# A change to a kernel

A Trainium2 kernel in Tile for eight cores. Each change is traced through the code before it is run; then its result is given, and at the end why.

## The inputs

From the reference program:

~~~python
kernel_name = 'mk_hybrid_d1_jaxref_r8_86414c'
~~~

The reference program's inputs, by name, type and shape, before any split over the cores:

~~~text
L0_attn_a_x: bfloat16 [4, 1024, 256]
L0_attn_a_q_w: bfloat16 [256, 256]
L0_attn_a_q_b: bfloat16 [256]
L0_attn_a_k_w: bfloat16 [256, 256]
L0_attn_a_k_b: bfloat16 [256]
L0_attn_a_v_w: bfloat16 [256, 256]
L0_attn_a_v_b: bfloat16 [256]
L0_attn_a_o_w: bfloat16 [256, 256]
L0_attn_a_o_b: bfloat16 [256]
L0_attn_b_Wq: bfloat16 [256, 256]
L0_attn_b_bq: bfloat16 [256]
L0_attn_b_Wk: bfloat16 [256, 256]
L0_attn_b_bk: bfloat16 [256]
L0_attn_b_Wv: bfloat16 [256, 256]
L0_attn_b_bv: bfloat16 [256]
L0_attn_b_Wo: bfloat16 [256, 256]
L0_attn_b_bo: bfloat16 [256]
L0_ffn_sw1: bfloat16 [2, 256, 176]
L0_ffn_sb1: bfloat16 [2, 176]
L0_ffn_sw2: bfloat16 [2, 176, 256]
L0_ffn_sb2: bfloat16 [2, 256]
L0_ffn_rw1: bfloat16 [32, 256, 176]
L0_ffn_rb1: bfloat16 [32, 176]
L0_ffn_rw2: bfloat16 [32, 176, 256]
L0_ffn_rb2: bfloat16 [32, 256]
L0_ffn_router_w: bfloat16 [256, 32]
L0_ffn_router_b: bfloat16 [32]
~~~

## The kernel

This version passes the check below.

~~~python
import numpy as np
import ml_dtypes
import concourse.bass as bass
import concourse.tile as tile
from concourse import mybir
BF = mybir.dt.bfloat16
F32 = mybir.dt.float32
AF = mybir.ActivationFunctionType
OP = mybir.AluOpType
AX = mybir.AxisListType
NT = 44
GROUPS = ((0,), (1,), (2,), (3,))
ORDER = tuple((L, g) for L in range(2) for g in range(len(GROUPS)))
NEG = -1.0e30
BIG = 3.0e38
def input_shard_spec():
    return {"L0_attn_a_x": (("core_a", "core_b"), None, None)}
class Slots:
    def __init__(self):
        self.t = 0
        self.work = {}
        self.ready = {}
        self.busy_m = False
        self.f_until = 0
        self.p_until = 0
        self.pool_until = 0
    def at(self, dt, ph, fn):
        self.work.setdefault(self.t + dt, {}).setdefault(ph, []).append(fn)
    def mark(self, key, dt):
        self.ready[key] = self.t + dt
    def ok(self, key):
        return self.ready.get(key, 1 << 30) <= self.t
    def drive(self, procs, until=1 << 30):
        idle = 0
        while (procs or self.work) and self.t < until:
            for p in list(procs):
                try:
                    next(p)
                except StopIteration:
                    procs.remove(p)
            cur = self.work.get(self.t, {})
            idle = 0 if cur else idle + 1
            assert idle < 100, "no progress"
            for ph in range(8):
                for fn in cur.get(ph, ()):
                    fn()
            self.work.pop(self.t, None)
            self.t += 1
def _consts():
    bf = ml_dtypes.bfloat16
    loc = np.arange(512)
    half, r = loc // 64, loc % 64
    kk = np.arange(128)
    maskb = np.where(kk[None, :] <= kk[:, None], 0.0, NEG).astype(np.float32)
    feac = np.zeros((2, 16, 4, 2, 128), np.float32)
    fear = np.zeros((2, 16, 512), np.float32)
    for c in range(2):
        own = 128 * half + 64 * c + r
        par = 128 * half + 64 * (1 - c) + r
        lim_own = half
        lim_par = half + (1 if c == 0 else 0)
        for s, (key, lim) in enumerate(((own, lim_own), (par, lim_par))):
            k4 = key.reshape(4, 128)
            feac[c, 0, :, s, :] = (k4 // 256) * 256
            feac[c, 1, :, s, :] = k4 % 256
            for i in range(1, 9):
                feac[c, 1 + i, :, s, :] = lim.reshape(4, 128) == i
        fear[c, 0] = -((own // 256) * 256)
        fear[c, 1] = -(own % 256)
        for i in range(1, 9):
            fear[c, 1 + i] = np.where(half < i, NEG, 0.0)
    fsel = np.zeros((16, 2, 2, 128), np.float32)
    for hh in range(4):
        for f in range(10):
            for L in range(2):
                if f >= 2:
                    fsel[f, L, :, 32 * hh + 19 + f] = 1.0
                elif L == 0:
                    fsel[f, L, 0, 32 * hh + 16 + f] = 1.0
                    fsel[f, L, 1, 32 * hh + 18 + f] = 1.0
    cst = np.zeros((128, 4), np.float32)
    for hh in range(4):
        cst[32 * hh + 18 : 32 * hh + 21, 0] = 1.0
        cst[32 * hh + 16 : 32 * hh + 18, 1] = 1.0
        cst[32 * hh + 20, 2] = 1.0
    ident = np.eye(128, dtype=np.float32)
    bsel = np.zeros((128, 2, 128), np.float32)
    for p in range(128):
        bsel[p, p // 64, 32 * ((p % 64) // 16) + p % 16] = 1.0
    sel = np.zeros((128, 128), np.float32)
    for p in range(128):
        sel[p // 4, p] = 1.0
    return dict(
        maskqk=maskb.astype(bf),
        maskkq=np.ascontiguousarray(maskb.T).astype(bf),
        feac=feac.reshape(2, 16, 1024).astype(bf),
        fear=fear.astype(bf),
        fsel=fsel.reshape(16, 512).astype(bf),
        cst=cst,
        ident=ident.astype(bf),
        sel=sel.astype(bf),
        bsel=bsel.reshape(128, 256).astype(bf),
    )
def kernel(tc, ins, outs):
    nc = tc.nc
    out = outs[0]
    K = _consts()
    dr = {k: nc.inline_tensor(v, name="cst_" + k) for k, v in K.items()}
    pid_sp = nc.sync.partition_id()
    c_sp = pid_sp % 2
    pid_v = nc.vector.partition_id()
    from contextlib import ExitStack
    with ExitStack() as st:
        W = st.enter_context(tc.sbuf_pool(name="w", bufs=1))
        P = st.enter_context(tc.sbuf_pool(name="p", bufs=1))
        WK = st.enter_context(tc.sbuf_pool(name="wk", bufs=2))
        HP = st.enter_context(tc.sbuf_pool(name="hp", bufs=8))
        PS = st.enter_context(tc.psum_pool(name="ps", bufs=2))
        PM = st.enter_context(tc.psum_pool(name="pm", bufs=2))
        PE2 = st.enter_context(tc.psum_pool(name="pe2", bufs=2))
        PY = st.enter_context(tc.psum_pool(name="py", bufs=1))
        PO = st.enter_context(tc.psum_pool(name="po", bufs=1))
        def ps(shape, dt=F32):
            return PS.tile(shape, dt, name="s", tag="s")
        xv = ins["L0_attn_a_x"][0].rearrange("(m h s r) d -> s h r m d", m=4, h=2, s=2, r=64)
        NG = range(len(GROUPS))
        n_of = [len(ms) for ms in GROUPS]
        xa = [P.tile([128, 4, 256], BF, name=f"xa{s}") for s in range(2)]
        xb = [[xa[s][:, GROUPS[g][0] : GROUPS[g][0] + n_of[g], :] for s in range(2)] for g in NG]
        def xload(m0, m1):
            for s in range(2):
                idx = c_sp if s == 0 else 1 - c_sp
                if m1 - m0 == 1:
                    nc.sync.dma_start(out=xa[s][:, m0, :], in_=xv[bass.ds(idx, 1), :, :, m0, :][0])
                    continue
                for h in range(2):
                    nc.sync.dma_start(
                        out=xa[s][64 * h : 64 * h + 64, m0:m1, :],
                        in_=xv[bass.ds(idx, 1), h, :, m0:m1, :][0],
                    )
        def const(name, shape, dt, dyn=False, eng=None):
            t = W.tile(shape, dt, name="k_" + name)
            src = dr[name][bass.ds(c_sp, 1), :, :][0] if dyn else dr[name][:, :]
            (eng or nc.sync).dma_start(out=t[:], in_=src)
            return t
        I = lambda n: ins["L0_" + n]
        def wload(name, eng, perm=False):
            t = W.tile([128, 2, 256], BF, name="raw_" + name)
            pat = "(p k) c -> p k c" if perm else "(k p) c -> p k c"
            eng.dma_start(out=t[:], in_=I(name)[:, :].rearrange(pat, p=128))
            return t
        def bcast_load(ap, n, name):
            t = W.tile([128, n], BF, name=name)
            nc.sync.dma_start(out=t[:], in_=ap.unsqueeze(0).broadcast_to([128, n]))
            return t
        pads = {}
        for n in ("WCa", "WRa", "WCb", "WRb"):
            pads[n] = W.tile([128, 2, 4, 4, 32], BF, name=n)
        feac = W.tile([128, 1024], BF, name="feac")
        fear = W.tile([128, 512], BF, name="fear")
        fsel = W.tile([128, 512], BF, name="fsel")
        for t in (fsel, feac, fear):
            nc.vector.memset(t[:], 0.0)
        raw = {}
        warm = W.tile([128, 4], F32, name="warm")
        xload(0, 1)
        ident = const("ident", [128, 128], BF, eng=nc.scalar)
        for n in ("attn_a_q_w", "attn_a_k_w", "attn_a_v_w"):
            raw[n] = wload(n, nc.scalar)
        cst = const("cst", [128, 4], F32)
        bsel = const("bsel", [128, 256], BF)
        bb = W.tile([128, 4, 2], BF, name="bb")
        for i, n in enumerate(("attn_a_q_b", "attn_a_k_b", "attn_b_bk", "attn_b_bq")):
            nc.sync.dma_start(out=bb[:, i, :], in_=I(n)[:].rearrange("(k p) -> p k", p=128))
        nc.sync.dma_start(out=fsel[0:16, :], in_=dr["fsel"][:, :])
        nc.sync.dma_start(out=feac[0:16, :], in_=dr["feac"][bass.ds(c_sp, 1), :, :][0])
        nc.sync.dma_start(out=fear[0:16, :], in_=dr["fear"][bass.ds(c_sp, 1), :, :][0])
        nhalf = W.tile([128, 4], F32, name="nhalf")
        nc.gpsimd.memset(nhalf[:], -0.5)
        for n in ("WCa", "WRa"):
            nc.gpsimd.memset(pads[n][:], 0.0)
        nc.vector.memset(warm[:], 0.0)
        nc.scalar.activation(warm[:], warm[:], AF.Exp)
        maskqk = const("maskqk", [128, 128], BF)
        xload(1, 4)
        biasp = W.tile([128, 4, 4], F32, name="biasp")
        def mkbias():
            bp = ps([128, 2, 4, 2])
            for gg in range(2):
                nc.tensor.matmul(
                    bp[:, gg], bsel[:, 128 * gg : 128 * gg + 128], bb[:].rearrange("p i k -> p (i k)"),
                    start=(gg == 0), stop=True, skip_group_check=True,
                )
            bo = biasp[:].rearrange("p i (k gg) -> p gg i k", gg=2)
            for i, (sc, col) in enumerate(((0.25, 0), (1.0, 1), (0.25, 2), (1.0, 3))):
                nc.vector.tensor_scalar(
                    out=bo[:, :, i], in0=bp[:, :, i], scalar1=sc, scalar2=cst[:, col : col + 1], op0=OP.mult, op1=OP.add
                )
        maskkq = const("maskkq", [128, 128], BF)
        raw["attn_a_o_w"] = wload("attn_a_o_w", nc.sync)
        rw = W.tile([128, 2, 32], BF, name="rw")
        nc.sync.dma_start(out=rw[:], in_=I("ffn_router_w")[:, :].rearrange("(p k) c -> p k c", p=128))
        sel = const("sel", [128, 128], BF)
        vbc = W.tile([128, 2, 2], BF, name="vbc")
        for i, n in enumerate(("attn_a_v_b", "attn_b_bv")):
            nc.sync.dma_start(out=vbc[:, i, :], in_=I(n)[:].rearrange("(k p) -> p k", p=128))
        obb = [bcast_load(I("attn_a_o_b")[:], 256, "oba"), bcast_load(I("attn_b_bo")[:], 256, "obb")]
        W1 = W.tile([128, 2, 32, 176], BF, name="W1")
        W1f = W1[:].rearrange("p k e h -> p k (e h)")
        def W1R(t):
            return 128, lambda k: W1f[:, k, t : t + 44 * 127 + 1 : 44]
        W1s = W.tile([128, 2, 2, 176], BF, name="W1s")
        W2 = W.tile([128, NT, 256], BF, name="W2")
        W2s = W.tile([128, 3, 256], BF, name="W2s")
        B2 = W.tile([34, 256], BF, name="B2")
        nc.sync.dma_start(out=W1s[:], in_=I("ffn_sw1")[:, :, :].rearrange("e (p k) h -> p e k h", p=128))
        nc.sync.dma_start(out=W2s[:, 0:2, :], in_=I("ffn_sw2")[:, 0:128, :].rearrange("e p d -> p e d"))
        for e in range(2):
            nc.sync.dma_start(out=W2s[48 * e : 48 * e + 48, 2, :], in_=I("ffn_sw2")[e, 128:176, :])
        w0s = W.tile([128, 2, 176], BF, name="w0s")
        w0r = W.tile([128, 32], BF, name="w0r")
        w0 = W.tile([128, 32, 176], BF, name="w0")
        nc.sync.dma_start(out=w0s[:], in_=I("ffn_sw1")[:, 0, :].unsqueeze(0).broadcast_to([128, 2, 176]))
        nc.sync.dma_start(out=w0r[:], in_=I("ffn_router_w")[0, :].unsqueeze(0).broadcast_to([128, 32]))
        nc.sync.dma_start(out=B2[0:32, :], in_=I("ffn_rb2")[:, :])
        nc.sync.dma_start(out=B2[32:34, :], in_=I("ffn_sb2")[:, :])
        W1r = W.tile([128, 32, 2, 176], BF, name="W1r")
        for q in range(4):
            nc.sync.dma_start(
                out=W1r[:, 8 * q : 8 * q + 8, :, :].rearrange("p e k h -> p e (k h)"),
                in_=I("ffn_rw1")[8 * q : 8 * q + 8, :, :].rearrange("e (p k) h -> p e (k h)", p=128),
            )
            nc.sync.dma_start(
                out=w0[:, 8 * q : 8 * q + 8, :],
                in_=I("ffn_rw1")[8 * q : 8 * q + 8, 0, :].unsqueeze(0).broadcast_to([128, 8, 176]),
            )
        w2v = I("ffn_rw2")[:, :, :].rearrange("e h d -> (e h) d").rearrange("(p t) d -> p t d", t=NT)
        for tq in range(4):
            nc.sync.dma_start(out=W2[:, 11 * tq : 11 * tq + 11, :], in_=w2v[:, 11 * tq : 11 * tq + 11, :])
        for n in ("attn_b_Wq", "attn_b_Wk", "attn_b_Wv"):
            raw[n] = wload(n, nc.sync, perm=True)
        raw["attn_b_Wo"] = wload("attn_b_Wo", nc.sync)
        def transpose_w(n, perm=True):
            tps = ps([128, 2, 256], BF)
            for k in range(2):
                for o in range(2):
                    src = raw[n][:, o, k::2] if perm else raw[n][:, o, 128 * k : 128 * k + 128]
                    nc.tensor.transpose(tps[:, k, 128 * o : 128 * o + 128], src, ident[:])
            return tps
        def padded(src, scale, name, eng):
            t = pads[name]
            if name[2] == "b":
                nc.gpsimd.memset(t[:], 0.0)
            if eng is nc.scalar:
                for k in range(2):
                    nc.scalar.activation(
                        t[:, k, :, :, 0:16].rearrange("p g h d -> p (g h) d"),
                        src[:, k, :].rearrange("p (c d) -> p c d", d=16), AF.Copy, scale=scale,
                    )
                return t
            for k in range(2):
                (eng or nc.vector).tensor_scalar(
                    out=t[:, k, :, :, 0:16].rearrange("p g h d -> p (g h) d"),
                    in0=src[:, k, :].rearrange("p (c d) -> p c d", d=16),
                    scalar1=scale, scalar2=None, op0=OP.mult,
                )
            return t
        def plain(src, name):
            t = W.tile([128, 2, 256], BF, name=name)
            nc.scalar.copy(t[:], src[:])
            return t
        WC, WR, WV, WO = [None, None], [None, None], [None, None], [None, None]
        eps = 1e-5
        S = Slots()
        def ln_a(tiles):
            n = len(tiles)
            mv = WK.tile([128, n, 2], F32, name=f"mv{n}", bufs=3)
            for i, t in enumerate(tiles):
                bs = WK.tile([128, 6], F32, name="bs")
                nc.vector.bn_stats(out=bs[:], in_=t)
                nc.vector.bn_aggr(out=mv[:, i, :], in_=bs[:])
            rs = WK.tile([128, n], F32, name=f"rs{n}", bufs=3)
            nc.gpsimd.tensor_scalar(out=rs[:], in0=mv[:, :, 1], scalar1=eps, scalar2=0.0, op0=OP.add, op1=OP.add)
            nc.gpsimd.tensor_tensor(out=rs[:], in0=rs[:], in1=nhalf[:, 0:n], op=OP.pow)
            return mv, rs
        def ln_b(tiles, mvrs, one=False):
            mv, rs = mvrs
            xns = []
            for i, t in enumerate(tiles):
                xn = WK.tile([128, 256], BF, name="xn", bufs=6)
                nc.vector.tensor_scalar(
                    out=xn[:], in0=t, scalar1=mv[:, i, 0:1], scalar2=rs[:, i : i + 1],
                    op0=OP.subtract, op1=OP.mult,
                )
                if one:
                    nc.vector.memset(xn[:, 0:1], 1.0)
                xns.append(xn)
            return xns
        def ln_stats(tiles, one=False):
            return ln_b(tiles, ln_a(tiles), one)
        def fill(cnt):
            if S.f_until >= S.t + 5:
                return
            t = ps([128, 512])
            for _ in range(cnt):
                nc.tensor.matmul(t[:], ident[:], feac[:, 0:512], start=True, stop=True, skip_group_check=True)
        def ln_turn(xns, dst, copy=None):
            for i, xn in enumerate(xns):
                tp = ps([128, 2, 128], BF)
                for k in range(2):
                    nc.tensor.transpose(tp[:, k, :], xn[:, k::2], ident[:])
                (copy or nc.vector.tensor_copy)(dst[:, :, 128 * i : 128 * i + 128], tp[:])
        def ln_slots(tiles, dst, d, one=False):
            box = []
            S.at(0, 5, lambda: box.extend(ln_stats(tiles, one)))
            S.at(d, 5, lambda: ln_turn(box, dst))
        RT = [P.tile([128, 4, 4, 128], BF, name=f"RT{L}") for L in range(2)]
        CT = [P.tile([128, 4, 4, 2, 128], BF, name=f"CT{L}") for L in range(2)]
        V = [P.tile([128, 4, 2, 16, 17], BF, name=f"V{L}") for L in range(2)]
        NM = [P.tile([128, 4, 32], BF, name=f"NM{i}") for i in range(4)]
        nmi = [0]
        def proj_qd(L, g, qd, xO, xP):
            m0, n = GROUPS[g][0], n_of[g]
            crp = ps([128, 384])
            cpf = crp[:, 0:256]
            cp = cpf.rearrange("p (m s k) -> p m s k", m=n, s=2)
            rp = crp[:, 256:384]
            for k in range(2):
                for s, xs in enumerate((xO, xP)):
                    nc.tensor.matmul(
                        cp[:, :, s, :], WC[L][:, k, qd, :, :].rearrange("p h d -> p (h d)"), xs[:, k, :],
                        start=(k == 0 and s == 0), stop=(k == 1), skip_group_check=True,
                    )
            nc.tensor.matmul(
                cpf, fsel[:, 256 * L : 256 * L + 128], feac[:, 256 * m0 : 256 * (m0 + n)],
                start=False, stop=True, skip_group_check=True,
            )
            for k in range(2):
                nc.tensor.matmul(
                    rp, WR[L][:, k, qd, :, :].rearrange("p h d -> p (h d)"), xO[:, k, :],
                    start=False, stop=False, skip_group_check=True,
                )
            nc.tensor.matmul(
                rp, fsel[:, 256 * L + 128 : 256 * L + 256], fear[:, 128 * m0 : 128 * (m0 + n)], start=False, stop=True,
                skip_group_check=True,
            )
            nc.scalar.activation(
                CT[L][:, qd, m0 : m0 + n].rearrange("p m s k -> p (m s k)"), cpf,
                AF.Identity, bias=biasp[:, 2 * L, qd : qd + 1],
            )
            nc.scalar.activation(
                RT[L][:, qd, m0 : m0 + n, :].rearrange("p m q -> p (m q)"), rp,
                AF.Identity, bias=biasp[:, 2 * L + 1, qd : qd + 1],
            )
        def proj_v(L, g, i, xO, xP):
            m = GROUPS[g][i]
            vp = ps([128, 2, 256])
            for s, xs in enumerate((xO, xP)):
                for k in range(2):
                    nc.tensor.matmul(
                        vp[:, s, :], xs[:, k, 128 * i : 128 * i + 128], WV[L][:, k, :],
                        start=(s == 0 and k == 0), stop=(k == 1), skip_group_check=True,
                    )
            nc.scalar.copy(
                V[L][:, m, :, :, 0:16].rearrange("p s h d -> p (s h) d"),
                vp[:].rearrange("p s (h d) -> p (s h) d", d=16),
            )
        def project(L, g, xO, xP):
            for qd in range(4):
                S.at(0, 5, lambda qd=qd: proj_qd(L, g, qd, xO, xP))
                S.mark(("proj", L, g, qd), 1)
                S.p_until = S.t + 2
                yield
                if qd == 0:
                    for i in range(n_of[g]):
                        S.at(0, 5, lambda i=i: proj_v(L, g, i, xO, xP))
                        S.mark(("v", L, g), 1)
                        yield
        RM = {}
        mcount, ecount = [0], [0]
        def mbank():
            mcount[0] += 1
            if S.t >= S.f_until and mcount[0] % 3 == 0:
                return PY.tile([128, 512], F32, name="y", tag="y")
            return PM.tile([128, 512], F32, name="m", tag="m")
        def ebank():
            ecount[0] += 1
            if S.t >= S.f_until and S.t >= S.p_until and ecount[0] % 3 == 0:
                return ps([128, 512])
            return PE2.tile([128, 512], F32, name="e", tag="e")
        def max_pair(L, g, qd, m, ch, pair, box):
            nch = 1 if m < 2 else 2
            ncols = min(256 * (m + 1) - 512 * ch, 512)
            hs = (2 * pair, 2 * pair + 1)
            tiles = {}
            def mms():
                for hh in hs:
                    tiles[hh] = mbank()
                    nc.tensor.matmul(
                        tiles[hh][:, 0:ncols],
                        RT[L][32 * hh : 32 * hh + 32, qd, m, :],
                        CT[L][32 * hh : 32 * hh + 32, qd, 2 * ch : 2 * ch + ncols // 256].rearrange("p m s k -> p (m s k)"),
                        start=True, stop=True, skip_group_check=True,
                    )
            def red():
                if "mx" not in box:
                    box["mx"] = WK.tile([128, 4, nch], F32, name=f"mx{nch}", bufs=4)
                for hh in hs:
                    if ch == nch - 1:
                        nc.tensor.matmul(
                            tiles[hh][:, ncols - 256 : ncols - 128], ident[:], maskqk[:],
                            start=False, stop=True, skip_group_check=True,
                        )
                for hh in hs:
                    nc.vector.tensor_reduce(
                        out=box["mx"][:, hh, ch : ch + 1], in_=tiles[hh][:, 0:ncols], axis=AX.X, op=OP.max
                    )
            S.at(0, 0, mms)
            S.at(0, 1, red)
        def max_done(L, g, qd, i, box):
            m = GROUPS[g][i]
            def neg():
                nm = NM[nmi[0] % 4]
                nmi[0] += 1
                box["nm"] = nm
                mx = box["mx"]
                if m < 2:
                    nc.vector.tensor_scalar(
                        out=nm[:, :, 20], in0=mx[:, :, 0], scalar1=-1.0, scalar2=None, op0=OP.mult
                    )
                else:
                    nc.vector.tensor_reduce(out=nm[:, :, 20], in_=mx[:], axis=AX.X, op=OP.max, negate=True)
            def turn():
                if i == 0:
                    RM[L, g, qd] = WK.tile([128, 256], BF, name="rm", bufs=4)
                tp = ps([128, 128], BF)
                nc.tensor.transpose(tp[:], box["nm"][:].rearrange("p h d -> p (h d)"), ident[:])
                nc.vector.tensor_tensor(
                    out=RM[L, g, qd][:, 128 * i : 128 * i + 128], in0=RT[L][:, qd, m, :], in1=tp[:], op=OP.add
                )
            S.at(0, 1, neg)
            S.at(1, 5, turn)
        def proc_max():
            for L, g in ORDER:
                for qd in range(4):
                    while not S.ok(("proj", L, g, qd)):
                        S.busy_m = False
                        yield
                    S.busy_m = True
                    for i, m in enumerate(GROUPS[g]):
                        box = {}
                        nch = 1 if m < 2 else 2
                        for ch in range(nch):
                            for j in range(2):
                                max_pair(L, g, qd, m, ch, S.t % 2, box)
                                if ch == nch - 1 and j == 1:
                                    max_done(L, g, qd, i, box)
                                    if i == n_of[g] - 1:
                                        S.mark(("rm", L, g, qd), 2)
                                yield
            S.busy_m = False
        def exp_units(g):
            ms = GROUPS[g]
            units, cur, used = [], [], 0
            for km in range(ms[-1] + 1):
                i0 = next(i for i, m in enumerate(ms) if m >= km)
                nq = 128 * (len(ms) - i0)
                if used + 2 * nq > 512:
                    units.append(cur)
                    cur, used = [], 0
                cur.append((km, i0, nq, used))
                used += 2 * nq
            units.append(cur)
            return units
        def exp_pair(L, g, qd, unit, pair, ob):
            ms = GROUPS[g]
            hs = (2 * pair, 2 * pair + 1)
            total = unit[-1][3] + 2 * unit[-1][2]
            tiles, pts = {}, {}
            def mms():
                for hh in hs:
                    tiles[hh] = ebank()
                st = True
                for km, i0, nq, c0 in unit:
                    for s in range(2):
                        for hh in hs:
                            nc.tensor.matmul(
                                tiles[hh][:, c0 + s * nq : c0 + (s + 1) * nq],
                                CT[L][32 * hh : 32 * hh + 32, qd, km, s, :],
                                RM[L, g, qd][32 * hh : 32 * hh + 32, 128 * i0 : 128 * i0 + nq],
                                start=st, stop=True, skip_group_check=True,
                            )
                        st = False
            def ex():
                for km, i0, nq, c0 in unit:
                    if km in ms:
                        for hh in hs:
                            nc.tensor.matmul(
                                tiles[hh][:, c0 : c0 + 128], ident[:], maskkq[:], start=False, stop=True,
                                skip_group_check=True,
                            )
                for hh in hs:
                    pts[hh] = WK.tile([128, 512], BF, name=f"P{hh}", tag=f"P{hh}", bufs=3)
                    nc.scalar.activation(pts[hh][:, 0:total], tiles[hh][:, 0:total], AF.Exp)
            def pv():
                if not ob:
                    ob.append(PO.tile([128, 512], F32, name="o", tag="o"))
                    ob.append(True)
                for hh in hs:
                    h = 4 * qd + hh
                    for km, i0, nq, c0 in unit:
                        for i in range(i0, len(ms)):
                            for s in range(2):
                                c = c0 + s * nq + 128 * (i - i0)
                                nc.tensor.matmul(
                                    ob[0][:, 68 * i + 17 * hh : 68 * i + 17 * hh + 17], pts[hh][:, c : c + 128], V[L][:, km, s, h, :],
                                    start=ob[1], stop=True, skip_group_check=True,
                                )
                                ob[1] = False
            S.at(0, 0, mms)
            S.at(0, 1, ex)
            S.at(1, 3, pv)
        def norm(qd, ob, on, n):
            oq = ob[0][:, 0 : 68 * n].rearrange("p (i h d) -> p i h d", i=n, h=4)
            rec = WK.tile([128, n, 4, 1], F32, name=f"rec{n}")
            nc.vector.reciprocal(rec[:], oq[:, :, :, 16:17])
            nc.vector.tensor_tensor(
                out=on[:, :, 4 * qd : 4 * qd + 4, :], in0=oq[:, :, :, 0:16],
                in1=rec[:].broadcast_to([128, n, 4, 16]), op=OP.mult,
            )
        def out_turn(on, oTs, n):
            for i in range(n):
                tp = ps([128, 2, 128], BF)
                for k in range(2):
                    nc.tensor.transpose(
                        tp[:, k, :], on[:, i, 8 * k : 8 * k + 8, :].rearrange("p h d -> p (h d)"), ident[:]
                    )
                oT = WK.tile([128, 2, 128], BF, name="oT", bufs=4)
                nc.scalar.copy(oT[:], tp[:])
                oTs.append(oT)
        def out_proj(L, g, oTs):
            for i in range(n_of[g]):
                yp = ps([128, 256])
                for k in range(2):
                    nc.tensor.matmul(yp[:], oTs[i][:, k, :], WO[L][:, k, :], start=(k == 0), stop=(k == 1))
                nc.vector.tensor_tensor(out=X[g][:, i, :], in0=X[g][:, i, :], in1=yp[:], op=OP.add)
        def proc_exp():
            for L, g in ORDER:
                n = n_of[g]
                on = WK.tile([128, n, 16, 16], BF, name=f"on{n}")
                units = exp_units(g)
                for qd in range(4):
                    while not (S.ok(("rm", L, g, qd)) and S.ok(("v", L, g))):
                        yield
                    ob = []
                    for u in units:
                        for j in range(2):
                            exp_pair(L, g, qd, u, 1 - S.t % 2, ob)
                            if u is units[-1] and j == 1:
                                S.at(1, 3, lambda qd=qd, ob=ob, on=on, n=n: norm(qd, ob, on, n))
                                if qd == 3:
                                    oTs = []
                                    S.at(2, 1, lambda on=on, oTs=oTs, n=n: out_turn(on, oTs, n))
                                    S.at(2, 5, lambda L=L, g=g, oTs=oTs: out_proj(L, g, oTs))
                                    S.mark(("x", L, g), 2)
                            yield
        G = [P.tile([128, n_of[g], 34], BF, name=f"G{g}") for g in NG]
        def router(g, xT):
            n = n_of[g]
            lp = ps([128, n, 32])
            for i in range(n):
                for k in range(2):
                    nc.tensor.matmul(
                        lp[:, i, :], xT[:, k, 128 * i : 128 * i + 128], rw[:, k, :],
                        start=(i == 0 and k == 0), stop=(k == 1), skip_group_check=True,
                    )
            lg = WK.tile([128, n, 32], F32, name=f"lg{n}")
            nc.vector.tensor_copy(lg[:], lp[:])
            m8 = WK.tile([128, n, 8], F32, name=f"m8{n}")
            nmx = WK.tile([128, n], F32, name=f"nmx{n}")
            ex = WK.tile([128, n, 32], F32, name=f"ex{n}")
            sm = WK.tile([128, n], F32, name=f"sm{n}")
            for i in range(n):
                nc.vector.max(out=m8[:, i, :], in_=lg[:, i, :])
            nc.vector.tensor_scalar(out=nmx[:], in0=m8[:, :, 0], scalar1=-1.0, scalar2=None, op0=OP.mult)
            for i in range(n):
                nc.scalar.activation(ex[:, i, :], lg[:, i, :], AF.Exp, bias=nmx[:, i : i + 1])
                nc.vector.scalar_tensor_tensor(
                    out=ex[:, i, :], in0=lg[:, i, :], scalar=m8[:, i, 5:6], in1=ex[:, i, :],
                    op0=OP.is_ge, op1=OP.mult, accum_out=sm[:, i : i + 1],
                )
            nc.vector.reciprocal(sm[:], sm[:])
            for i in range(n):
                nc.vector.tensor_scalar(
                    out=G[g][:, i, 0:32], in0=ex[:, i, :], scalar1=sm[:, i : i + 1], scalar2=None, op0=OP.mult
                )
        GT, GB = {}, {}
        def gates(L, g):
            n = n_of[g]
            gp = ps([34, 128 * n], BF)
            for i in range(n):
                nc.tensor.transpose(gp[:, 128 * i : 128 * i + 128], G[g][:, i, :], ident[:])
            GT[L, g] = WK.tile([34, 128 * n], BF, name=f"gT{n}")
            nc.vector.tensor_copy(GT[L, g][:], gp[:])
        def gates2(L, g):
            n = n_of[g]
            gbp = ps([128, 128 * n])
            nc.tensor.matmul(gbp[:], sel[0:34, :], GT[L, g][:], start=True, stop=True)
            GB[L, g] = WK.tile([128, 128 * n], BF, name=f"gb{n}")
            nc.vector.tensor_copy(GB[L, g][:], gbp[:])
        def w1s(t):
            if t < 2:
                return 128, lambda k: W1s[:, t, k, 0:128]
            return 96, lambda k: W1x[:, k, :]
        def w2s(t):
            return (W2s[:, t, :], 128) if t < 2 else (W2s[0:96, 2, :], 96)
        def ffn(L, g, xT, xres, dst):
            fb = {}
            n = n_of[g]
            nq = 128 * n
            per = 4 // n
            jobs = [(lo, min(lo + per, 3), True) for lo in range(0, 3, per)]
            jobs += [(lo, lo + per, False) for lo in range(0, NT, per)]
            def yacc(i, lhsT, rhs):
                if "y" not in fb:
                    fb["y"] = PY.tile([128, n, 256], F32, name="y", tag="y")
                    fb["st"] = True
                nc.tensor.matmul(fb["y"][:, i, :], lhsT, rhs, start=fb["st"], stop=True, skip_group_check=True)
                fb["st"] = False
            def first(lo, hi, shared, hsb):
                hp = ps([128, per, nq])
                hs = HP.tile([128, per, nq], BF, name="hs", tag="hs")
                hsb.append(hs)
                w1f = w1s if shared else W1R
                for i, t in enumerate(range(lo, hi)):
                    kk, aps = w1f(t)
                    for k in range(2):
                        nc.tensor.matmul(
                            hp[0:kk, i, :], aps(k), xT[:, k, :],
                            start=(i == 0 and k == 0), stop=(k == 1), skip_group_check=True,
                        )
                if not shared:
                    nc.scalar.activation(hs[:], hp[:], AF.Relu)
                else:
                    full = min(hi, 2) - lo
                    if full > 0:
                        nc.scalar.activation(hs[:, 0:full, :], hp[:, 0:full, :], AF.Relu, scale=0.5)
                    if hi == 3:
                        nc.scalar.activation(hs[0:96, 2 - lo, :], hp[0:96, 2 - lo, :], AF.Relu, scale=0.5)
            def gate(hsb, eng):
                eng.tensor_tensor(
                    out=hsb[0][:], in0=hsb[0][:],
                    in1=GB[L, g][:].unsqueeze(1).broadcast_to([128, per, nq]), op=OP.mult,
                )
            def second(lo, hi, shared, hsb):
                for i, t in enumerate(range(lo, hi)):
                    w2, kk = w2s(t) if shared else (W2[:, t, :], 128)
                    for q in range(n):
                        yacc(q, hsb[0][0:kk, i, 128 * q : 128 * q + 128], w2)
            def bias2():
                for q in range(n):
                    yacc(q, GT[L, g][:, 128 * q : 128 * q + 128], B2[:, :])
            gslot = S.ready["gb", L, g]
            for j, (lo, hi, shared) in enumerate(jobs):
                hsb = []
                S.f_until = S.t + 5
                a = (lo, hi, shared, hsb)
                S.at(0, 2, lambda a=a: first(*a))
                if not shared:
                    eng = nc.vector if S.t < S.pool_until or (not S.busy_m and j % 3) else nc.gpsimd
                    S.at(max(0, gslot - S.t), 2, lambda hsb=hsb, eng=eng: gate(hsb, eng))
                    S.at(max(3, gslot + 2 - S.t), 4, lambda a=a: second(*a))
                else:
                    S.at(2, 4, lambda a=a: second(*a))
                if j == 4:
                    S.at(max(1, gslot - S.t), 4, bias2)
                if j == len(jobs) - 1:
                    def fin():
                        for q in range(n):
                            nc.vector.tensor_tensor(
                                out=dst[:, q, :], in0=xres[:, q, :], in1=fb["y"][:, q, :], op=OP.add
                            )
                    S.at(3, 4, fin)
                yield
        base = [None, None]
        def mkbase(L):
            if L == 0:
                WO[0] = plain(transpose_w("attn_a_o_w", perm=False), "WOa")
            else:
                WV[1], WO[1] = raw["attn_b_Wv"], raw["attn_b_Wo"]
            bp = ps([128, 256])
            for k in range(2):
                nc.tensor.matmul(
                    bp[:], vbc[:, L, k : k + 1].broadcast_to([128, 128]), WO[L][:, k, :], start=(k == 0), stop=(k == 1)
                )
            b_ = W.tile([128, 256], F32, name=f"base{L}")
            nc.vector.tensor_tensor(out=b_[:], in0=bp[:], in1=obb[L][:], op=OP.add)
            base[L] = b_
        X = [P.tile([128, n_of[g], 256], F32, name=f"X{g}") for g in NG]
        xO = [P.tile([128, 2, 128 * n_of[g]], BF, name=f"xO{g}") for g in NG]
        xP = [P.tile([128, 2, 128 * n_of[g]], BF, name=f"xP{g}") for g in NG]
        xF = [P.tile([128, 2, 128 * n_of[g]], BF, name=f"xF{g}") for g in NG]
        W1x = W.tile([128, 2, 96], BF, name="W1x")
        def late():
            for k in range(2):
                nc.gpsimd.tensor_tensor(out=rw[:, k, :], in0=rw[:, k, :], in1=w0r[:], op=OP.subtract)
                nc.gpsimd.tensor_tensor(out=W1s[:, :, k, :], in0=W1s[:, :, k, :], in1=w0s[:], op=OP.subtract)
            for e in range(2):
                nc.gpsimd.tensor_copy(W1x[:, :, 48 * e : 48 * e + 48], W1s[:, e, :, 128:176])
                nc.sync.dma_start(out=W1x[0:1, 0, 48 * e : 48 * e + 48], in_=I("ffn_sb1")[e, 128:176].unsqueeze(0))
            nc.sync.dma_start(out=rw[0:1, 0, :], in_=I("ffn_router_b")[:].unsqueeze(0))
            nc.sync.dma_start(out=W1s[0:1, :, 0, :], in_=I("ffn_sb1")[:, :].unsqueeze(0))
        def fold(q, k, eng):
            eng.tensor_tensor(
                out=W1[:, k, 4 * q : 4 * q + 4, :], in0=W1r[:, 4 * q : 4 * q + 4, k, :],
                in1=w0[:, 4 * q : 4 * q + 4, :], op=OP.subtract,
            )
            if k == 0:
                nc.sync.dma_start(
                    out=W1[0:1, 0, 4 * q : 4 * q + 4, :], in_=I("ffn_rb1")[4 * q : 4 * q + 4, :].unsqueeze(0)
                )
        def addbase(L, g):
            for mm in range(n_of[g]):
                nc.gpsimd.tensor_tensor(
                    out=X[g][:, mm, :], in0=(xb[g][0] if L == 0 else X[g])[:, mm, :], in1=base[L][:], op=OP.add
                )
        def exchange(g):
            with tc.collective(replica_groups=[list(range(8))], shared_outs=[ev[g][:]], sems=1) as cc:
                (recv,) = cc.sems
                cc.remote_dma_broadcast_einops(
                    ev[g][:], xO[g][:].rearrange("p k c -> p (k c)"), remote_sem=recv, repeat="R p f -> S p R f"
                )
                cc.wait_inc(recv, 16, acquire=[ev[g][:]])
            evq = ev[g][:].rearrange("p (b s) f -> p b s f", s=2)
            nc.vector.tensor_copy(
                xP[g][:].rearrange("p k c -> p (k c)"),
                evq[:, bass.ds(pid_v // 2, 1), bass.ds(1 - pid_v % 2, 1), :].rearrange("p a b f -> p (a b f)"),
            )
        ov = out[:, :, :].rearrange("b (m h c r) d -> b c h r m d", m=4, h=2, c=2, r=64)
        def output(g, yo):
            with tc.collective(replica_groups=[list(range(8))], shared_outs=[ev[g][:]], sems=1) as cc:
                (recv,) = cc.sems
                cc.remote_dma_broadcast_einops(
                    ev[g][:], yo[:].rearrange("p m c -> p (m c)"), remote_sem=recv, repeat="R p f -> S p R f"
                )
                cc.wait_inc(recv, 16, acquire=[ev[g][:]])
            for h in range(2):
                for c in range(2):
                    for i, m in enumerate(GROUPS[g]):
                        (nc.sync if c == 0 else nc.scalar).dma_start(
                            out=ov[:, c, h, :, m, :].rearrange("b r d -> r b d"),
                            in_=ev[g][64 * h : 64 * h + 64, c::2, 256 * i : 256 * i + 256],
                        )
        ev = [P.tile([128, 8, 256 * n_of[g]], BF, name=f"ev{g}") for g in NG]
        yo = [P.tile([128, n_of[g], 256], BF, name=f"yo{g}") for g in NG]
        def setup0():
            WC[0] = padded(transpose_w("attn_a_q_w"), 0.25, "WCa", None)
            WR[0] = padded(transpose_w("attn_a_k_w"), 1.0, "WRa", nc.scalar)
        def setup1():
            WV[0] = plain(transpose_w("attn_a_v_w"), "WVa")
        def padb():
            WC[1] = padded(raw["attn_b_Wk"], 0.25, "WCb", nc.gpsimd)
            WR[1] = padded(raw["attn_b_Wq"], 1.0, "WRb", nc.gpsimd)
        def xtiles(g):
            return [X[g][:, i, :] for i in range(n_of[g])]
        LNB = {}
        def proc_proj():
            def src(g, s):
                return [xb[g][s][:, i, :] for i in range(n_of[g])]
            def pre(g, stage):
                for s in range(2):
                    if stage == 0:
                        LNB[g, s] = ln_a(src(g, s))
                    elif stage == 1:
                        LNB[g, s] = ln_b(src(g, s), LNB[g, s])
                    else:
                        ln_turn(LNB[g, s], (xO, xP)[s][g], nc.scalar.copy if g == 0 and s else None)
            def begin():
                pre(0, 0)
                nc.gpsimd.memset(V[0][:, :, :, :, 16:17], 1.0)
                for t in NM:
                    nc.gpsimd.memset(t[:], 0.0)
                for t in G:
                    nc.gpsimd.memset(t[:, :, 32:34], 0.5)
                nc.gpsimd.memset(V[1][:, :, :, :, 16:17], 1.0)
                pre(0, 1)
                setup0()
                pre(0, 2)
                mkbias()
                setup1()
            S.at(0, 5, begin)
            for g in NG[1:]:
                for stage in range(3):
                    S.at((0, 2, 4, 6)[g] + stage, 5, lambda g=g, stage=stage: pre(g, stage))
            yield
            S.at(6, 5, lambda: mkbase(0))
            S.at(7, 6, lambda: [addbase(0, i) for i in NG])
            S.at(8, 6, late)
            pq = [(q, 0) for q in range(8)] + [(q, 1) for q in range(2)]
            for i, (q, k) in enumerate(pq):
                S.at(4 + i, 7, lambda q=q, k=k: fold(q, k, nc.gpsimd))
            for q in range(2, 8):
                S.at(8 + q, 7, lambda q=q: fold(q, 1, nc.vector))
            S.at(17, 7, padb)
            for g in NG:
                yield from project(0, g, xO[g], xP[g])
            S.at(0, 5, lambda: mkbase(1))
            yield
            for g in NG:
                while not S.ok(("xo", g)):
                    yield
                yield from project(1, g, xO[g], xP[g])
        def proc_ln():
            for L, g in ORDER:
                while not S.ok(("x", L, g)):
                    yield
                box = []
                S.at(0, 6, lambda g=g, box=box: box.append(ln_a(xtiles(g))))
                S.at(1, 1, lambda g=g, box=box: box.append(ln_b(xtiles(g), box[0], True)))
                S.at(1, 5, lambda g=g, box=box: (fill(6), ln_turn(box[1], xF[g])))
                S.at(2, 0, lambda: fill(2))
                S.at(2, 1, lambda g=g: router(g, xF[g]))
                S.at(3, 5, lambda L=L, g=g: gates(L, g))
                S.at(4, 1, lambda L=L, g=g: gates2(L, g))
                S.mark(("xf", L, g), 2)
                S.mark(("gb", L, g), 4)
        def proc_ffn():
            for L, g in ORDER:
                while not S.ok(("xf", L, g)):
                    yield
                yield from ffn(L, g, xF[g], X[g], X[g] if L == 0 else yo[g])
                if L == 0:
                    box = []
                    S.at(3, 5, lambda g=g, box=box: box.append(ln_a(xtiles(g))))
                    S.at(4, 1, lambda g=g, box=box: box.append(ln_b(xtiles(g), box[0])))
                    S.at(4, 5, lambda g=g, box=box: ln_turn(box[1], xO[g]))
                    S.at(4, 6, lambda g=g: exchange(g))
                    S.at(6, 6, lambda g=g: addbase(1, g))
                    S.mark(("xo", g), 9)
                    S.pool_until = S.t + 8
                else:
                    S.at(2, 6, lambda g=g: output(g, yo[g]))
        procs = [proc_max(), proc_exp(), proc_ln(), proc_ffn(), proc_proj()]
        with tc.manual_schedule(engines={mybir.EngineType.PE, mybir.EngineType.DVE, mybir.EngineType.Pool}):
            S.drive(procs, until=18)
        with tc.manual_schedule(engines={mybir.EngineType.PE}):
            S.drive(procs)
~~~

## The check

Each version is built for the chip and then run in the instruction-level simulator with its race detector on. The run must end, and the outputs must be finite and agree with the reference within bounds. A version can fail by a data race, a semaphore race, a deadlock, NaN or inf, wrong values, a read of memory that it has not written, or a refusal by the build. The simulator fills memory that was never written with NaN and refuses most reads of bytes that still belong to an earlier tile. Tile gives a tile its slot at its first write; tiles of one tag take their slots in the order in which the code first writes them, while other ready work may be reordered; a deadlock over slots is found when the kernel is built.

## Change 1, to the kernel above

~~~diff
--- before.py
+++ after.py
@@ -92,7 +92,7 @@
         sel[p // 4, p] = 1.0
     return dict(
         maskqk=maskb.astype(bf),
-        maskkq=np.ascontiguousarray(maskb.T).astype(bf),
+        keep=np.ascontiguousarray(np.where(maskb.T < 0, 0.0, BIG).astype(np.float32)).astype(bf),
         feac=feac.reshape(2, 16, 1024).astype(bf),
         fear=fear.astype(bf),
         fsel=fsel.reshape(16, 512).astype(bf),
@@ -196,7 +196,7 @@
                 nc.vector.tensor_scalar(
                     out=bo[:, :, i], in0=bp[:, :, i], scalar1=sc, scalar2=cst[:, col : col + 1], op0=OP.mult, op1=OP.add
                 )
-        maskkq = const("maskkq", [128, 128], BF)
+        keep = const("keep", [128, 128], BF)
         raw["attn_a_o_w"] = wload("attn_a_o_w", nc.sync)
         rw = W.tile([128, 2, 32], BF, name="rw")
         nc.sync.dma_start(out=rw[:], in_=I("ffn_router_w")[:, :].rearrange("(p k) c -> p k c", p=128))
@@ -235,11 +235,12 @@
                 in_=I("ffn_rw1")[8 * q : 8 * q + 8, 0, :].unsqueeze(0).broadcast_to([128, 8, 176]),
             )
         w2v = I("ffn_rw2")[:, :, :].rearrange("e h d -> (e h) d").rearrange("(p t) d -> p t d", t=NT)
-        for tq in range(4):
-            nc.sync.dma_start(out=W2[:, 11 * tq : 11 * tq + 11, :], in_=w2v[:, 11 * tq : 11 * tq + 11, :])
-        for n in ("attn_b_Wq", "attn_b_Wk", "attn_b_Wv"):
-            raw[n] = wload(n, nc.sync, perm=True)
-        raw["attn_b_Wo"] = wload("attn_b_Wo", nc.sync)
+        def load2():
+            for tq in range(4):
+                nc.sync.dma_start(out=W2[:, 11 * tq : 11 * tq + 11, :], in_=w2v[:, 11 * tq : 11 * tq + 11, :])
+            for n in ("attn_b_Wq", "attn_b_Wk", "attn_b_Wv"):
+                raw[n] = wload(n, nc.sync, perm=True)
+            raw["attn_b_Wo"] = wload("attn_b_Wo", nc.sync)
         def transpose_w(n, perm=True):
             tps = ps([128, 2, 256], BF)
             for k in range(2):
@@ -492,16 +493,16 @@
                             )
                         st = False
             def ex():
+                pt = WK.tile([128, 2, 512], BF, name=f"P{pair}", tag=f"P{pair}", bufs=3)
+                for j, hh in enumerate(hs):
+                    pts[hh] = pt[:, j, :]
+                    nc.scalar.activation(pt[:, j, 0:total], tiles[hh][:, 0:total], AF.Exp)
                 for km, i0, nq, c0 in unit:
                     if km in ms:
-                        for hh in hs:
-                            nc.tensor.matmul(
-                                tiles[hh][:, c0 : c0 + 128], ident[:], maskkq[:], start=False, stop=True,
-                                skip_group_check=True,
-                            )
-                for hh in hs:
-                    pts[hh] = WK.tile([128, 512], BF, name=f"P{hh}", tag=f"P{hh}", bufs=3)
-                    nc.scalar.activation(pts[hh][:, 0:total], tiles[hh][:, 0:total], AF.Exp)
+                        nc.vector.tensor_tensor(
+                            out=pt[:, :, c0 : c0 + 128], in0=pt[:, :, c0 : c0 + 128],
+                            in1=keep[:].unsqueeze(1).broadcast_to([128, 2, 128]), op=OP.min,
+                        )
             def pv():
                 if not ob:
                     ob.append(PO.tile([128, 512], F32, name="o", tag="o"))
@@ -801,6 +802,7 @@
                 S.at(4 + i, 7, lambda q=q, k=k: fold(q, k, nc.gpsimd))
             for q in range(2, 8):
                 S.at(8 + q, 7, lambda q=q: fold(q, 1, nc.vector))
+            S.at(9, 7, load2)
             S.at(17, 7, padb)
             for g in NG:
                 yield from project(0, g, xO[g], xP[g])
@@ -817,7 +819,7 @@
                 box = []
                 S.at(0, 6, lambda g=g, box=box: box.append(ln_a(xtiles(g))))
                 S.at(1, 1, lambda g=g, box=box: box.append(ln_b(xtiles(g), box[0], True)))
-                S.at(1, 5, lambda g=g, box=box: (fill(6), ln_turn(box[1], xF[g])))
+                S.at(1, 5, lambda L=L, g=g, box=box: (fill(6 if L + g else 2), ln_turn(box[1], xF[g])))
                 S.at(2, 0, lambda: fill(2))
                 S.at(2, 1, lambda g=g: router(g, xF[g]))
                 S.at(3, 5, lambda L=L, g=g: gates(L, g))
~~~

### Trace

1. The diff, hunk by hunk.
- `_consts`: `maskkq` (0 / NEG) becomes `keep` (0 / BIG), [128,128] bf16.
- Constant load: the SBUF tile `k_keep` replaces `k_maskkq` at the same size.
- Loads of `W2` (four pieces) and the four `raw_attn_b_*` tiles move into a function `load2`.
- `ex`: two mask matmuls per diagonal block into the `e` banks go. Tags P0..P3 of [128,512] become P0, P1 of [128,2,512], bufs=3. A Vector `min` on `pt` against `keep` is added.
- `proc_proj`: `S.at(9, 7, load2)` is added.
- `proc_ln`: the first argument of `fill` becomes `6 if L + g else 2`.

2. Constant. `maskb[q,k]` is 0 where k <= q, so `maskb.T` has the key on the partition and the query on the free axis. `keep` is 0 where key > query and 3.0e38 elsewhere. The bf16 maximum is about 3.39e38, so BIG stays finite after `.astype(bf)`. The score tile in `exp_pair` uses `CT` as lhsT, so partitions are keys and columns are queries, the same orientation. For ex = exp(score) >= 0, `min` with 0 gives 0 and `min` with 3e38 leaves the value unchanged. The old form gave exp(-1e30 + s) = 0, so the values agree.

3. Question: can the unmasked exponent overflow and leave inf or NaN? In layer 0, `feac` rows 0 and 1 hold key positions and `fear` rows 0 and 1 hold negated query positions, so a future key adds key - query. A diagonal block holds two halves 128 positions apart. A half-1 key against a half-0 query has lim 1, and `fear[c, 1 + i] = np.where(half < i, NEG, 0.0)` gives it -1e30, so exp is 0. Within a half r spans 0..63, so the excess is at most 63.
The subtracted row maximum, still masked through `maskqk` in `red`, includes the query's own key at offset 0. The exponent is therefore at most 63 plus a difference of two scaled dot products. exp(63) is about 2e27, and overflow needs a difference beyond about 25, where the dot products of 16 normalized and projected values carry the 0.25 scale. Layer 1 sets no position columns in `fsel`, so only the dot-product difference remains there. Were inf reached, `OP.min` with 0 would return 0; no multiplication by zero makes a NaN. The weight magnitudes are not printed, so a little doubt stays about a transient inf, but none reaches `pv`.

4. Which columns need the mask? Groups hold one m each, so nq = 128 and every km uses 256 columns. g=0: km 0 at c0=0, total 256. g=1: km 0 at 0, km 1 at 256, total 512. g=2: the second unit is km 2 at c0=0, total 256. g=3: the second unit has km 3 at 256, total 512. `if km in ms` picks km = g, and `c0 : c0 + 128` is its s=0 half. All masked columns lie inside `pt[:, j, 0:total]`, which both activations of the pair have written. Does `pv` read past total? Its c is c0 + 128*s, at most total - 128, so no unwritten column is read.

5. Is the Vector instruction legal? Both inputs and the output are bf16 in SBUF, start at partition 0, and have shape [128,2,128]; the broadcast has step 0 on the middle dim. The inputs share a start quadrant, which keeps it clear of the two-input hang that the Trainium skill gives for inputs in different quadrants. Output and in0 are exactly the same elements, and `tensor_tensor` has no 2-port mode, so the overlap trouble of the split streams does not arise. ACT writes `pt`, DVE rewrites it, PE reads it: all are accesses of one tile, and Tile orders each pair. `pts[hh] = pt[:, j, :]` is a view of that tile, so the later slice `[:, c : c + 128]` is still tracked.

6. Pool tags. Old: 4 tags x 1024 B x 3 = 12288 B. New: 2 tags x 2048 B x 3 = 12288 B. There is no growth. Trips alternate pairs through `1 - S.t % 2`; the two j trips are consecutive ticks, so each pair comes once per unit. A tile of pair 0 written at tick t is last read by `pv` at t+1. The same tag's fourth tile comes no earlier than t+6, so its slot release lies behind PE work already earlier in PE order.

7. Can the fixed DVE order before tick 18 close a cycle? At tick t, `ex` is phase 1, after `mms` at phase 0. The `min` waits for ACT, ACT waits for the phase-0 matmuls, and for a `pt` slot freed by an older `pv`. All are earlier in traced order. `pv` at t+1 phase 3 waits for a `min` already placed on DVE. After tick 18 only PE keeps the fixed order, and the same dependencies point backwards. In PSUM, the removed matmuls carried no start; the last score matmul now completes the bank before ACT reads it, through the tile dependency. The bank is no longer written between `mms` and the activation, and its release still follows the activation.

8. Does `load2` precede every reader? `proc_proj` yields at tick 0 and runs its `S.at` lines at tick 1, so `load2` runs at tick 10 phase 7.
- `padb`, `S.at(17, 7, padb)`, is at tick 18; it reads `raw["attn_b_Wk"]` and `raw["attn_b_Wq"]`, filled at 10.
- `mkbase(1)` follows four `project` calls of 5 yields each, tick 21; it reads Wv and Wo.
- W2: proj marks for qd 0..3 are 2, 4, 5, 6; `proc_max` runs 2-3, 4-5, 6-7, 8-9, marking rm at 5, 7, 9, 11. `proc_exp` runs 5-6, 7-8, 9-10, 11-12 and marks x at 14. `proc_ln` at 14 marks xf 16 and gb 18. `ffn` issues its shared job at 16, the first routed job at 17, and that job's `second` at max(3, 18+2-17) = 3 ticks later, tick 20. That is after 10.
The four W2 pieces 0:11, 11:22, 22:33, 33:44 cover all NT = 44.

9. Could the moved DMAs stall the sync queue in a circle? Ahead of them in traced order stand the `late` transfers of tick 9 and the first six `fold` row transfers, waiting on Pool work whose inputs are loads issued in setup. Pool's `padb`, the only Pool reader of `load2` data, comes at tick 18. No earlier Pool work needs it, so the queue drains. The `raw_` tiles keep distinct names in `W`, each with one slot.

10. Names and `fill`. `maskkq` had its one use in `ex`, now removed, and `keep` is loaded in setup before any `ex`. In the changed line `fill(2)` occurs only for L=0, g=0; its tile is scratch that nothing reads, and the lambda binds L by default argument. The count changes only filler matmuls.

11. Forecast. The riskiest new access is the late W2 load against `second`, closed by `S.at(9, 7, load2)` at tick 10 against a read at tick 20. Next comes the unmasked exp, closed by the half-masking in `fear` and by `min` with 0. No fault was found; a pass is expected.

Verdict before the run: it passes the check (chance of passing: 90 in 100).

### Result

The version produced NaN or inf.

~~~text
concourse.bass_interp.WorkerFailure: Worker process crashed during simulation: 1 (exit code 1), 2 (exit code 1)
Worker 1 raised bass_rust.NonfiniteError: dt.float32@e_434_set:[[512, 128], [1, 256]]_acted has 1 nonfinite elements, 0.0030517578125%
(The other workers' errors are in this exception's `raised`, and on stderr.)
~~~

## Trying a fix

Worker 1's message says that an activation over 256 columns of the fp32 tile `e_434` gave 1 nonfinite value; 1 of 128 x 256 is 0.00305%. The `e` tiles feed the `AF.Exp` in `ex`. The change removed the `maskkq` matmul that stood before it, so future keys are exponentiated. In layer 0 a future key in the query's half gains up to 63 over the own key that the masked row maximum covers. A dot-product difference above about 25.7 then passes 88.7, where fp32 exp overflows; layer 0 is likely, the message does not name it. `OP.min` on `pt` comes after the inf. A repair has to bound the masked scores before the exp. The Vector `min` can do that on the score banks with NEG in `keep`, leaving the mask matmuls out and the paired tiles in.

~~~diff
--- before.py
+++ after.py
@@ -93,5 +93,5 @@
     return dict(
         maskqk=maskb.astype(bf),
-        keep=np.ascontiguousarray(np.where(maskb.T < 0, 0.0, BIG).astype(np.float32)).astype(bf),
+        keep=np.ascontiguousarray(np.where(maskb.T < 0, NEG, BIG).astype(np.float32)).astype(bf),
         feac=feac.reshape(2, 16, 1024).astype(bf),
         fear=fear.astype(bf),
@@ -494,14 +494,15 @@
                         st = False
             def ex():
+                for km, i0, nq, c0 in unit:
+                    if km in ms:
+                        for hh in hs:
+                            nc.vector.tensor_tensor(
+                                out=tiles[hh][:, c0 : c0 + 128], in0=tiles[hh][:, c0 : c0 + 128],
+                                in1=keep[:], op=OP.min,
+                            )
                 pt = WK.tile([128, 2, 512], BF, name=f"P{pair}", tag=f"P{pair}", bufs=3)
                 for j, hh in enumerate(hs):
                     pts[hh] = pt[:, j, :]
                     nc.scalar.activation(pt[:, j, 0:total], tiles[hh][:, 0:total], AF.Exp)
-                for km, i0, nq, c0 in unit:
-                    if km in ms:
-                        nc.vector.tensor_tensor(
-                            out=pt[:, :, c0 : c0 + 128], in0=pt[:, :, c0 : c0 + 128],
-                            in1=keep[:].unsqueeze(1).broadcast_to([128, 2, 128]), op=OP.min,
-                        )
             def pv():
                 if not ob:
~~~

Future scores become at most -1e30 before the exp and give 0; the others pass `min` with 3e38 unchanged. The new access is a Vector fp32 write into the score bank, with one PSUM input, between the last score matmul and the activation. It follows `mms` of the same tick in traced order, so no cycle is seen in the fixed DVE order. Space is unchanged. The remaining risk is a fault behind the moved loads, which looks small. Chance of passing: 87 in 100.

The patched version passed the check.

The run confirms that bounding the masked scores before `AF.Exp` cures the fault for the check; the patched version was not run on a chip. The layer stays unproven. Given up is the one `min` per head pair on bf16 tiles: two on the fp32 score banks now stand between matmuls and exp. A `maskkq` matmul there would also serve.

## Why change 1 failed

The check holds an activation's own result to be finite, whatever a later instruction does to it. The unchanged kernel met this because the `maskkq` matmul with `start=False` put -1e30 into the bank before `AF.Exp`, so every future key of the s=0 half gave 0. By the code's arithmetic the later `min` against 0 also turns an inf into 0, so the inf would not have reached `pv`.

On a chip. Only the checker objects to this; by the code and the pages no harm to the result on a chip follows (not run).

The trace in hindsight. Step 3 went wrong. It computed the excess of 63 and the missing margin of about 25, and then closed on "`OP.min` with 0 would return 0" and "none reaches `pv`". That answers what happens downstream, while the check lists "NaN or inf" as a failure and the message shows that the run stops at the activation's own result.

It also rested on an unproved belief that the dot products stay below that margin. Nothing printed bounds them: `RT` and `CT` come from projections with no clip, and `nc.vector.tensor_reduce` in `red` takes its maximum after `maskqk`, so it cannot bound a future key. With 63 of about 88.7 spent by position alone, the step should have stayed open.

Step 11 repeats the error by closing the unmasked exp with `min`. In the s=0 half, half-masking in `fear` removes only keys across halves. The tick counts of step 8, the slot bytes of step 6 and the column ranges of step 4 stand on recount. Step 7's remark that the bank is no longer written between `mms` and the activation holds for the failing version only: in the patched version the Vector `min` writes it there.

To carry over. When a causal mask moves from before an exponential to after it, bound the exponent of the masked entries against float32 overflow. Under this check a later `min` to 0 does not excuse an inf in the activation's own result.
